# A change to a kernel

A Trainium2 kernel in Tile. Each change is traced through the code before it is run; then its result is given, and at the end why.

## The inputs

From the reference program:

~~~python
kernel_name = 'mk_cond_resid_d2_seqx_r8_4ef627'
~~~

The reference program's inputs, by name, type and shape:

~~~text
x: float32 [64, 32, 512]
itok_B_0_15: int32 [64]
itok_Bx16_0_63: int32 [64, 16]
itok_B_207_1644: int32 [64]
L0_cond_weights: float32 [16, 32, 32]
L1_cond_Wq: float32 [4096, 512]
L1_cond_Wk: float32 [1024, 512]
L1_cond_Wv: float32 [1024, 512]
L1_cond_Wo: float32 [512, 4096]
L1_cond_q_norm_w: float32 [128]
L1_cond_k_norm_w: float32 [128]
L1_cond_k_cache: float32 [64, 32, 8, 128]
L1_cond_v_cache: float32 [64, 32, 8, 128]
~~~

## The kernel

This version passes the check below.

~~~python
import math
from contextlib import ExitStack
import numpy as np
import concourse.bass as bass
import concourse.tile as tile
from concourse import mybir
from concourse.masks import make_identity
from concourse._compat import with_exitstack
F32 = mybir.dt.float32
I32 = mybir.dt.int32
AF = mybir.ActivationFunctionType
ALU = mybir.AluOpType
AX = mybir.AxisListType
PSUM = bass.MemoryType.PSUM
DRAM = bass.MemoryType.DRAM
P = 128
B, S, HID = 64, 32, 512
D, HQ, HK = 128, 32, 8
REP = HQ // HK
PAGES, PSIZE, NPP = 64, 32, 16
L = NPP * PSIZE
LK = L + S
NCOND = 16
BT = P // S
NT = B // BT
NHH = 2
GH = HK // NHH
QH = GH * REP
KC = HID // P
VC = L // P
THETA = 10000.0
EPS = 1e-6
SCALE = 1.0 / math.sqrt(D)
NEG = -1e30
PSLOT = P // PSIZE
TWO_PI = 2.0 * math.pi
C1 = 6.28125
C2 = float((np.float32(TWO_PI - C1).view(np.uint32) & np.uint32(0xFFFFF000)).view(np.float32))
C3 = TWO_PI - C1 - C2
ROUND = 12582912.0
PI_IN = 3.1415925
ZROW = PAGES * PSIZE
DIRECT = 2 * BT
PIECES = PAGES * PSIZE // P
WARM = 24
TRIG = 2
DEN_LOW, DEN_HIGH = 1e-15, 1e15
@with_exitstack
def cond_resid_paged_attention_kernel(
    ctx: ExitStack,
    tc: tile.TileContext,
    x: bass.AP,
    cond: bass.AP,
    lens: bass.AP,
    lens_row: bass.AP,
    pages: bass.AP,
    pages_v: bass.AP,
    w_cond: bass.AP,
    wq: bass.AP,
    wk: bass.AP,
    wv: bass.AP,
    wo: bass.AP,
    qn_w: bass.AP,
    kn_w: bass.AP,
    kt: bass.AP,
    vc: bass.AP,
    inv_freq: bass.AP,
    out: bass.AP,
):
    nc = tc.nc
    HD = D // 2
    const = ctx.enter_context(tc.tile_pool(name="const", bufs=1))
    dram = ctx.enter_context(tc.tile_pool(name="dram", bufs=1, space=DRAM))
    whole = ExitStack()
    whole.enter_context(tc.manual_schedule(engines={mybir.EngineType.SP}))
    opening = ExitStack()
    opening.enter_context(tc.manual_schedule())
    cond_sb = const.tile([P, NT], I32, tag="cond", name="cond_sb")
    nc.sync.dma_start(cond_sb, cond)
    lens_sb = const.tile([P, NT], I32, tag="lens", name="lens_sb")
    nc.scalar.dma_start(lens_sb, lens)
    freq = const.tile([P, HD], F32, tag="freq", name="freq")
    nc.scalar.dma_start(freq, inv_freq.partition_broadcast(P))
    norm_w = {}
    for name, src in (("q", qn_w), ("k", kn_w)):
        norm_w[name] = const.tile([P, D], F32, tag=f"norm_{name}", name=f"norm_{name}")
        nc.scalar.dma_start(norm_w[name], src.partition_broadcast(P))
    pages_sb = const.tile([B, NPP], I32, tag="pages", name="pages_sb")
    nc.scalar.dma_start(pages_sb, pages)
    lens_all_i = const.tile([P, B], I32, tag="lens_all_i", name="lens_all_i")
    nc.scalar.dma_start(lens_all_i, lens_row.partition_broadcast(P))
    part_i = const.tile([P, 1], I32, tag="part_i", name="part_i")
    nc.gpsimd.iota(part_i, pattern=[[0, 1]], base=0, channel_multiplier=1)
    ident = const.tile([P, P], F32, tag="ident", name="ident")
    make_identity(nc, ident)
    row_i = const.tile([P, 1], I32, tag="row_i", name="row_i")
    nc.vector.tensor_scalar(row_i, part_i, S - 1, None, ALU.bitwise_and)
    row = const.tile([P, 1], F32, tag="row", name="row")
    nc.vector.tensor_copy(row, row_i)
    cond_idx = const.tile([P, NT], I32, tag="cond_idx", name="cond_idx")
    nc.vector.tensor_scalar(cond_idx, cond_sb, float(S), row, ALU.mult, ALU.add)
    part = const.tile([P, 1], F32, tag="part", name="part")
    nc.vector.tensor_copy(part, part_i)
    v_idx = const.tile([P, B, VC], I32, tag="v_idx", name="v_idx")
    valid = const.tile([P, DIRECT, VC], F32, tag="valid", name="valid")
    v_row = const.tile([P, DIRECT * VC], I32, tag="v_row", name="v_row")
    pos = const.tile([P, NT], F32, tag="pos", name="pos")
    lens_all = const.tile([P, B], F32, tag="lens_all", name="lens_all")
    cos = const.tile([P, NT, HD], F32, tag="cos", name="cos")
    sin = const.tile([P, NT, HD], F32, tag="sin", name="sin")
    half_pi = const.tile([P, 1], F32, tag="half_pi", name="half_pi")
    minus_half = const.tile([P, GH], F32, tag="minus_half", name="minus_half")
    rden = const.tile([P, NHH * NT * BT, GH], F32, tag="rden", name="rden")
    key_no = {}
    def positions():
        nc.vector.memset(half_pi, math.pi / 2)
        nc.vector.memset(minus_half, -0.5)
        nc.vector.tensor_copy(pos, lens_sb)
        nc.vector.tensor_scalar(pos, pos, row, None, ALU.add)
    def angles(t0, tmp):
        t1 = t0 + TRIG
        n = TRIG * HD
        ang, turns, red = (tmp[:, i, :] for i in range(3))
        nc.vector.tensor_tensor(
            ang.rearrange("p (t f) -> p t f", f=HD),
            freq.unsqueeze(1).to_broadcast([P, TRIG, HD]),
            pos[:, t0:t1].unsqueeze(2).to_broadcast([P, TRIG, HD]),
            ALU.mult,
        )
        nc.vector.tensor_scalar(turns, ang, 1.0 / TWO_PI, ROUND, ALU.mult, ALU.add)
        nc.vector.tensor_scalar(turns, turns, ROUND, None, ALU.subtract)
        nc.vector.scalar_tensor_tensor(red, turns, -C1, ang, ALU.mult, ALU.add)
        nc.vector.scalar_tensor_tensor(red, turns, -C2, red, ALU.mult, ALU.add)
        nc.vector.scalar_tensor_tensor(red, turns, -C3, red, ALU.mult, ALU.add)
        nc.vector.tensor_scalar(red, red, PI_IN, -PI_IN, ALU.min, ALU.max)
        nc.scalar.activation(sin[:, t0:t1, :].rearrange("p t f -> p (t f)"), red, AF.Sin)
        nc.scalar.activation(turns, red, AF.Abs)
        nc.scalar.activation(
            cos[:, t0:t1, :].rearrange("p t f -> p (t f)"),
            turns,
            AF.Sin,
            bias=half_pi,
            scale=-1.0,
        )
    def keys_there(to, n):
        for c in range(VC):
            nc.vector.tensor_scalar(to[:, :, c], lens_all[:, 0:n], key_no[c], None, ALU.is_gt)
    def cached_rows(pages_at):
        row2 = const.tile([P, 1], F32, tag="row2", name="row2")
        nc.vector.tensor_scalar(row2, row, float(NHH), None, ALU.mult)
        nc.vector.tensor_scalar(
            v_row,
            pages_at[:, 0 : DIRECT * VC],
            float(PSIZE * NHH),
            row2,
            ALU.mult,
            ALU.add,
        )
        nc.vector.tensor_copy(lens_all, lens_all_i)
        for c in range(VC):
            key_no[c] = const.tile([P, 1], F32, tag=f"key{c}", name=f"key{c}")
            nc.vector.tensor_scalar_add(key_no[c], part, float(c * P))
        keys_there(valid, DIRECT)
    def table_rows(pages_at, there, at):
        keys_there(there.rearrange("p (b c) -> p b c", c=VC), B)
        past = const.tile([P, 1], F32, tag="past", name="past")
        nc.vector.tensor_scalar_add(past, row, -float(ZROW))
        nc.vector.tensor_scalar(at, pages_at, float(PSIZE), past, ALU.mult, ALU.add)
        nc.vector.tensor_tensor(at, at, there, ALU.mult)
        nc.vector.tensor_scalar_add(
            v_idx.rearrange("p b c -> p (b c)"), at, float(ZROW)
        )
    x1t_d = [
        dram.tile([P, KC * P], F32, tag=f"x1t_d{t}", name=f"x1t_d{t}") for t in range(NT)
    ]
    v_tab = [
        dram.tile([ZROW + 1, GH * (D + 1)], F32, tag=f"v_tab{hh}", name=f"v_tab{hh}")
        for hh in range(NHH)
    ]
    acc_d = [dram.tile([P, HID], F32, tag=f"acc_d{t}", name=f"acc_d{t}") for t in range(NT)]
    def run(exact):
        with ExitStack() as pools:
            steps_of(exact, pools)
    def steps_of(exact, pools):
        def pool(name, bufs, **kw):
            return pools.enter_context(
                tc.tile_pool(name=f"{name}_{int(exact)}", bufs=bufs, **kw)
            )
        wpool = pool("weights", 1)
        kv = pool("kv", 1 if exact else 2)
        act = pool("act", 2)
        work = pool("work", 2)
        small = pool("small", 4)
        if exact:
            ps_s = pool("ps_s", 1, space=PSUM)
            ps_t = pool("ps_t", 2, space=PSUM)
            ps_o = pool("ps_o", 2, space=PSUM)
            ps_p = pool("ps_p", 2, space=PSUM)
        else:
            ps_s = pool("ps_s", 2, space=PSUM)
            ps_o = pool("ps_o", 2, space=PSUM)
            ps_p = pool("ps_p", BT, space=PSUM)
        uid = f"x{int(exact)}"
        v_bufs = [
            wpool.tile([P, VC, GH, D + 1], F32, tag=f"v{i}", name=f"v{i}_{uid}")
            for i in range(2)
        ]
        vn_bufs = [
            wpool.tile([P, GH, D + 1], F32, tag=f"vn{i}", name=f"vn{i}_{uid}")
            for i in range(2)
        ]
        wt = {}
        def load_w(kind, hh, g=0):
            if kind == "q":
                src = wq[:, (hh * QH + g * REP) * D : (hh * QH + (g + 1) * REP) * D]
            elif kind == "o":
                src = wo[(hh * QH + g * REP) * D : (hh * QH + (g + 1) * REP) * D, :]
            else:
                src = (wk if kind == "k" else wv)[:, hh * GH * D : (hh + 1) * GH * D]
            t = wpool.tile(
                [P, 4, 512], F32, tag=f"w{kind}{g}", name=f"w{kind}{g}_{hh}_{uid}"
            )
            wt[kind, hh, g] = t
            if kind == "o" and not exact:
                src = src.rearrange("(h j p) e -> h p j e", h=REP, p=S)
                for h in range(REP):
                    nc.sync.dma_start(t[h * S : (h + 1) * S, :, :], src[h])
                return
            nc.sync.dma_start(t, src.rearrange("(c p) e -> p c e", p=P))
        def load_cond_weights(t):
            w_sel = work.tile([P, S], F32, tag="w_sel", name=f"w_sel_{t}_{uid}")
            nc.gpsimd.indirect_dma_start(
                out=w_sel,
                out_offset=None,
                in_=w_cond,
                in_offset=bass.IndirectOffsetOnAxis(ap=cond_idx[:, t : t + 1], axis=0),
            )
            return w_sel
        def load_x(t):
            xt = work.tile([P, HID], F32, tag="acc", name=f"xt_{t}_{uid}", bufs=3)
            nc.sync.dma_start(xt, x[t * P : (t + 1) * P, :])
            return xt, load_cond_weights(t)
        last_k = []
        def load_k(hh, b):
            k_raw = kv.tile([P, NPP, GH, PSIZE], F32, tag="k_t", name=f"k_t_{hh}_{b}_{uid}")
            with ExitStack() as order:
                if exact and last_k:
                    order.enter_context(tc.issue_after(last_k[0]))
                _, page = nc.values_load_multi_w_load_instructions(
                    pages_sb[b : b + 1, :],
                    engines=[mybir.EngineType.SP],
                    min_val=0,
                    max_val=PAGES - 1,
                    skip_runtime_bounds_check_because="a block table names pages of the cache",
                )
            for j in range(NPP):
                ins = nc.sync.dma_start(
                    k_raw[:, j, :, :].rearrange("p g r -> p (g r)"),
                    kt[hh, bass.ds(page[j], 1)].rearrange("o d e -> (o d) e"),
                )
            last_k[:] = [ins.ins]
            return k_raw
        def mask_v(b, c, raw):
            v_t, ok = v_bufs[b % 2], valid[:, b, c : c + 1]
            nc.vector.tensor_scalar(v_t[:, c, :, 0:D], raw, ok, None, ALU.mult)
            nc.vector.tensor_copy(v_t[:, c, :, D], ok.to_broadcast([P, GH]))
        def load_v(hh, b):
            v_t = v_bufs[b % 2]
            if not exact and not hh and b < DIRECT:
                if b < BT:
                    own = wpool.tile([P, VC, GH, D], F32, tag=f"wo{b}", name=f"raw_{b}")
                for c in range(VC):
                    if b < BT:
                        raw = own[:, c, :, :]
                    else:
                        raw = work.tile([P, GH, D], F32, tag="raw", name=f"raw_{b}_{c}")
                    nc.gpsimd.indirect_dma_start(
                        out=raw.rearrange("p g d -> p (g d)"),
                        out_offset=None,
                        in_=vc,
                        in_offset=bass.IndirectOffsetOnAxis(
                            ap=v_row[:, b * VC + c : b * VC + c + 1], axis=0
                        ),
                    )
                    if b:
                        mask_v(b, c, raw)
                return v_t if b else (v_t, own)
            for c in range(VC):
                nc.gpsimd.indirect_dma_start(
                    out=v_t[:, c, :, :].rearrange("p g d -> p (g d)"),
                    out_offset=None,
                    in_=v_tab[hh],
                    in_offset=bass.IndirectOffsetOnAxis(ap=v_idx[:, b, c : c + 1], axis=0),
                )
            return v_t
        staged = []
        def table_piece(hh, i):
            st = work.tile([P, GH, D + 1], F32, tag="raw", name=f"tab{hh}_{i}")
            nc.vector.memset(st[:, :, D : D + 1], 1.0)
            nc.sync.dma_start(
                st[:, :, 0:D],
                vc.rearrange("(p k h) (g d) -> h k p g d", p=P, h=NHH, g=GH)[hh, i],
            )
            staged.append((hh, i, st))
        def store_piece():
            hh, i, st = staged.pop()
            nc.sync.dma_start(
                v_tab[hh][0:ZROW, :].rearrange("(p k) e -> k p e", p=P)[i],
                st.rearrange("p g d -> p (g d)"),
            )
        def zero_row(hh):
            zeros = work.tile([1, GH * (D + 1)], F32, tag="raw", name=f"zeros{hh}")
            nc.vector.memset(zeros, 0.0)
            nc.sync.dma_start(v_tab[hh][ZROW : ZROW + 1, :], zeros)
        class Step:
            def __init__(self, n):
                self.n, self.hh, self.t = n, n // NT, n % NT
                self.name = f"{n}_{uid}"
                self.qt = {}
        def x1_a(st, mix=True):
            nonlocal x_next
            t = st.t
            if st.hh:
                st.acc = work.tile([P, HID], F32, tag="acc", name=f"acc_{st.name}", bufs=3)
                nc.sync.dma_start(st.acc, acc_d[t])
                st.x1t = work.tile([P, KC, P], F32, tag="x1t", name=f"x1t_{st.name}", bufs=1)
                nc.sync.dma_start(st.x1t.rearrange("p c q -> p (c q)"), x1t_d[t])
                return
            st.acc, w_sel = x_next
            st.bd = bd = work.tile([P, P], F32, tag="bd", name=f"bd_{st.name}")
            nc.gpsimd.memset(bd, 0.0)
            for i in range(BT):
                blk = slice(i * S, (i + 1) * S)
                nc.vector.tensor_copy(bd[blk, blk], w_sel[blk, :])
            if mix:
                x1_c(st)
            if t + 1 < NT and exact:
                x_next = load_x(t + 1)
        def x1_c(st):
            pm = ps_p.tile([P, 512], F32, tag="pp", name=f"pmix_{st.name}")
            nc.tensor.matmul(pm, st.bd, st.acc, start=True, stop=True)
            nc.vector.tensor_tensor(st.acc, pm, st.acc, ALU.add)
        def x1_b(st):
            if st.hh:
                return
            pm = ps_p.tile([P, KC, P], F32, tag="pp", name=f"px1t_{st.name}")
            for c in range(KC):
                nc.tensor.transpose(pm[:, c, :], st.acc[:, c * P : (c + 1) * P], ident)
            st.x1t = work.tile([P, KC, P], F32, tag="x1t", name=f"x1t_{st.name}", bufs=1)
            nc.scalar.copy(st.x1t, pm)
            nc.sync.dma_start(x1t_d[st.t], st.x1t.rearrange("p c q -> p (c q)"))
        def rot_tables(st):
            st.rot = {}
            c, s = cos[:, st.t, :], sin[:, st.t, :]
            for name, w in norm_w.items():
                cw = work.tile(
                    [P, 2, HD],
                    F32,
                    tag=f"cw_{name}",
                    name=f"cw_{name}_{st.name}",
                    bufs=1,
                )
                sw = work.tile(
                    [P, 2, HD],
                    F32,
                    tag=f"sw_{name}",
                    name=f"sw_{name}_{st.name}",
                    bufs=1,
                )
                w1, w2 = w[:, 0:HD], w[:, HD:D]
                nc.gpsimd.tensor_tensor(cw[:, 0, :], w1, c, ALU.mult)
                nc.gpsimd.tensor_tensor(cw[:, 1, :], w2, c, ALU.mult)
                nc.vector.scalar_tensor_tensor(
                    sw[:, 0, :], w2, -1.0, s, ALU.mult, ALU.mult
                )
                nc.gpsimd.tensor_tensor(sw[:, 1, :], w1, s, ALU.mult)
                st.rot[name] = cw, sw
        def project(st, w, name):
            pp = ps_p.tile([P, 512], F32, tag="pp", name=name)
            for c in range(KC):
                nc.tensor.matmul(
                    pp, st.x1t[:, c, :], w[:, c, :], start=(c == 0), stop=(c == KC - 1)
                )
            return pp
        def norm_rope(st, pp, name, kind):
            cw, sw = st.rot[kind]
            p4 = pp.rearrange("p (h e f) -> p h e f", h=4, e=2)
            sq = work.tile([P, 4, D], F32, tag="w2", name=f"sq_{name}", bufs=1)
            nc.scalar.activation(
                sq.rearrange("p h d -> p (h d)"), pp, AF.Square, scale=1.0 / math.sqrt(D)
            )
            ms = small.tile([P, 4], F32, tag="ms", name=f"ms_{name}")
            nc.vector.tensor_reduce(ms, sq, AX.X, ALU.add)
            nc.vector.tensor_scalar_add(ms, ms, EPS)
            rs = small.tile([P, 4], F32, tag="rs", name=f"rs_{name}")
            nc.gpsimd.tensor_tensor(rs, ms, minus_half, ALU.pow)
            r = work.tile([P, 4, 2, HD], F32, tag="w1", name=f"rope_{name}")
            u = work.tile([P, 4, 2, HD], F32, tag="w2", name=f"ropeu_{name}", bufs=1)
            nc.vector.tensor_tensor(
                r.rearrange("p h e f -> p h (e f)"),
                pp.rearrange("p (h d) -> p h d", h=4),
                cw.rearrange("p e f -> p (e f)").unsqueeze(1).to_broadcast([P, 4, D]),
                ALU.mult,
            )
            for e in range(2):
                nc.vector.tensor_tensor(
                    u[:, :, e, :],
                    p4[:, :, 1 - e, :],
                    sw[:, e, :].unsqueeze(1).to_broadcast([P, 4, HD]),
                    ALU.mult,
                )
            nc.vector.tensor_tensor(r, r, u, ALU.add)
            rd = r.rearrange("p h e f -> p h (e f)")
            nc.vector.tensor_tensor(
                rd, rd, rs.unsqueeze(2).to_broadcast([P, 4, D]), ALU.mult
            )
            return rd
        def transposed(rd, name):
            pt = ps_p.tile([P, 4, P], F32, tag="pp", name=f"pt_{name}")
            for h in range(4):
                nc.tensor.transpose(pt[:, h, :], rd[:, h, :], ident)
            return pt
        def k_a(st):
            if st.n or exact:
                rot_tables(st)
            name = f"k_{st.name}"
            pp = project(st, wt["k", st.hh, 0], f"pp_{name}")
            st.k_rope = norm_rope(st, pp, name, "k")
        def k_b(st):
            pt = transposed(st.k_rope, f"k_{st.name}")
            st.kn = act.tile([P, GH, P], F32, tag="kn", name=f"kn_{st.name}")
            nc.scalar.copy(st.kn, pt)
        def v_a(st):
            pp = project(st, wt["v", st.hh, 0], f"pp_v_{st.name}")
            st.vn = vn_bufs[st.n % 2]
            nc.scalar.copy(st.vn[:, :, 0:D], pp.rearrange("p (g d) -> p g d", g=GH))
        def q_a(st, g):
            name = f"q_{st.name}_{g}"
            pp = project(st, wt["q", st.hh, g], f"pp_{name}")
            st.qt[g] = norm_rope(st, pp, name, "q")
        def q_b(st, g):
            pt = transposed(st.qt[g], f"q_{st.name}_{g}")
            qt = act.tile([P, BT, REP, S], F32, tag=f"qt{g}", name=f"qt_{st.name}_{g}")
            nc.scalar.copy(
                qt.rearrange("p b h s -> p h b s"),
                pt.rearrange("p h (b s) -> p h b s", b=BT),
            )
            st.qt[g] = qt
        def out_proj(st):
            po = ps_p.tile([P, HID], F32, tag="pp", name=f"pout_{st.name}")
            for i in range(QH):
                nc.tensor.matmul(
                    po,
                    st.ot[:, i, :],
                    wt["o", st.hh, i // 4][:, i % 4, :],
                    start=(i == 0),
                    stop=(i == QH - 1),
                )
            nc.vector.tensor_tensor(st.acc, po, st.acc, ALU.add)
            if exact or st is steps[-1]:
                store(st)
        def store(st):
            nc.sync.dma_start(
                out[st.t * P : (st.t + 1) * P, :] if st.hh else acc_d[st.t], st.acc
            )
        def new_ot(st):
            st.ot = act.tile([P, QH, P], F32, tag="ot", name=f"ot_{st.name}", bufs=1)
        class Batch:
            def __init__(self, st, bt):
                self.st, self.bt = st, bt
                self.n = st.n * BT + bt
                self.name = f"{st.name}_{bt}"
                self.b = st.t * BT + bt
                self.k_raw = load_k(st.hh, self.b)
                self.k, self.pr = {}, {}
            def load_values(self):
                self.v_t = load_v(self.st.hh, self.b)
        last = {}
        def queries(ba, g):
            return ba.st.qt[g][:, ba.bt].rearrange("p h s -> p (h s)")
        def head_keys(ba, g):
            k = work.tile([P, NPP, PSIZE], F32, tag="kh", name=f"kh_{ba.name}_{g}", bufs=4)
            last["dve"] = nc.vector.tensor_copy(k, ba.k_raw[:, :, g, :]).ins
            ba.k[g] = k.rearrange("p j r -> p (j r)")
        def scores(ba, g):
            ps = ps_s.tile([P, VC, P], F32, tag="ps", name=f"ps_{ba.name}_{g}")
            for c in range(VC):
                nc.tensor.matmul(
                    ps[:, c, :],
                    ba.k[g][:, c * P : (c + 1) * P],
                    queries(ba, g),
                    start=True,
                    stop=True,
                )
            pr = work.tile([P, VC, P], F32, tag="pr", name=f"pr_{ba.name}_{g}", bufs=3)
            last["act"] = nc.scalar.activation(pr, ps, AF.Exp, scale=SCALE).ins
            ba.pr[g] = pr
        def new_scores(st):
            ps = ps_p.tile([P, GH, P], F32, tag="pp", name=f"psn_{st.name}")
            for g in range(GH):
                for bt in range(BT):
                    own = slice(bt * S, (bt + 1) * S)
                    nc.tensor.matmul(
                        ps[own, g, :],
                        st.kn[:, g, own],
                        st.qt[g][:, bt].rearrange("p h s -> p (h s)"),
                        start=True,
                        stop=True,
                    )
            st.pn = work.tile([P, GH, P], F32, tag="pn", name=f"pn_{st.name}", bufs=1)
            nc.scalar.activation(st.pn, ps, AF.Exp, scale=SCALE)
        def new_values(st, g0):
            if g0 == 0:
                st.nv = work.tile(
                    [P, BT, GH, D + 1], F32, tag="nv", name=f"nv_{st.name}", bufs=1
                )
            pv = [
                ps_p.tile([P, 2, D + 1], F32, tag="pp", name=f"pnv_{st.name}_{g0}_{bt}")
                for bt in range(BT)
            ]
            for i in range(2):
                for bt in range(BT):
                    own = slice(bt * S, (bt + 1) * S)
                    nc.tensor.matmul(
                        pv[bt][:, i, :],
                        st.pn[own, g0 + i, :],
                        st.vn[own, g0 + i, :],
                        start=True,
                        stop=True,
                    )
            for bt in range(BT):
                nc.scalar.copy(st.nv[:, bt, g0 : g0 + 2, :], pv[bt])
        def values(ba, g):
            if g % 2 == 0:
                ba.po = ps_o.tile([P, 2, D + 1], F32, tag="po", name=f"po_{ba.name}_{g}")
            for c in range(VC):
                nc.tensor.matmul(
                    ba.po[:, g % 2, :],
                    ba.pr[g][:, c, :],
                    ba.v_t[:, c, g, :],
                    start=(c == 0),
                    stop=(c == VC - 1),
                )
            if g == 0:
                ba.o = work.tile([P, GH, D], F32, tag="o", name=f"o_{ba.name}", bufs=1)
            if g % 2:
                both = slice(g - 1, g + 1)
                t = ba.st.nv[:, ba.bt, both, :]
                nc.vector.tensor_tensor(t, ba.po, t, ALU.add)
                rd = rden[:, ba.n, both]
                nc.vector.reciprocal(rd, t[:, :, D])
                nc.vector.tensor_tensor(
                    ba.o[:, both, :],
                    t[:, :, 0:D],
                    rd.unsqueeze(2).to_broadcast([P, 2, D]),
                    ALU.mult,
                )
        def turn(ba):
            nc.vector.transpose(
                ba.st.ot[:, :, ba.bt * S : (ba.bt + 1) * S],
                ba.o.rearrange("p g (j d) -> p (g j) d", d=S),
            )
        def exact_batch(ba, key_no):
            st, bt = ba.st, ba.bt
            ba.load_values()
            vn_b = kv.tile([S, GH, D + 1], F32, tag="vn_b", name=f"vn_b_{ba.name}")
            nc.gpsimd.dma_start(vn_b, st.vn[bt * S : (bt + 1) * S, :, :])
            mask = kv.tile([P, LK], F32, tag="mask", name=f"mask_{ba.name}")
            nc.vector.tensor_scalar(
                mask, key_no, lens_all[:, ba.b : ba.b + 1], NEG, ALU.is_ge, ALU.mult
            )
            for g in range(GH):
                name = f"{ba.name}_{g}"
                q = queries(ba, g)
                ps = ps_s.tile([P, LK], F32, tag="ps", name=f"ps_{name}")
                nc.tensor.matmul(
                    ps[:, 0:L], q, ba.k_raw[:, :, g, :], start=True, stop=True
                )
                nc.tensor.matmul(
                    ps[:, L:LK],
                    q,
                    st.kn[:, g, bt * S : (bt + 1) * S],
                    start=True,
                    stop=True,
                )
                p = work.tile([P, LK], F32, tag="sm", name=f"sm_{name}")
                nm = small.tile([P, 1], F32, tag="nm", name=f"nm_{name}")
                nc.vector.tensor_tensor_reduce(
                    p, ps, mask, -SCALE, 3.0e38, ALU.add, ALU.min, nm
                )
                den = small.tile([P, 1], F32, tag="den", name=f"den_{name}")
                nc.scalar.activation(p, p, AF.Exp, bias=nm, scale=-1.0, accum_out=den)
                rd = small.tile([P, 1], F32, tag="rd", name=f"rd_{name}")
                nc.vector.reciprocal(rd, den)
                nc.vector.tensor_scalar(p, p, rd, None, ALU.mult)
                pt = ps_t.tile([P, VC, P], F32, tag="pt", name=f"ppt_{name}")
                for c in range(VC):
                    nc.tensor.transpose(pt[:, c, :], p[:, c * P : (c + 1) * P], ident)
                po = ps_o.tile([P, 2, P], F32, tag="po", name=f"po_{name}")
                nc.tensor.transpose(po[0:S, 1, :], p[:, L:LK], ident)
                pts = work.tile([P, VC + 1, P], F32, tag="pts", name=f"pts_{name}")
                nc.scalar.copy(pts[:, 0:VC, :], pt)
                nc.scalar.copy(pts[0:S, VC, :], po[0:S, 1, :])
                o = po[:, 0, :]
                for c in range(VC):
                    nc.tensor.matmul(
                        o, ba.v_t[:, c, g, 0:D], pts[:, c, :], start=(c == 0), stop=False
                    )
                nc.tensor.matmul(
                    o, vn_b[:, g, 0:D], pts[0:S, VC, :], start=False, stop=True
                )
                nc.vector.tensor_copy(
                    st.ot[:, g * REP : (g + 1) * REP, bt * S : (bt + 1) * S],
                    o.rearrange("p (h s) -> p h s", h=REP),
                )
        steps = [Step(n) for n in range(NHH * NT)]
        x_next = load_x(0)
        if exact:
            nc.gpsimd.memset(vn_bufs[0], 0.0)
            nc.gpsimd.memset(vn_bufs[1], 0.0)
            key_no = wpool.tile([P, LK], F32, tag="key_no", name="key_no")
            key_no_i = work.tile([P, LK], I32, tag="sm", name="key_no_i")
            nc.gpsimd.iota(key_no_i, pattern=[[1, LK]], base=0, channel_multiplier=0)
            nc.vector.tensor_copy(key_no, key_no_i)
            nc.vector.memset(key_no[:, L:LK], -1e9)
            for st in steps:
                if st.t == 0:
                    load_w("k", st.hh)
                    load_w("v", st.hh)
                    for g in range(GH):
                        load_w("q", st.hh, g)
                        load_w("o", st.hh, g)
                x1_a(st)
                x1_b(st)
                k_a(st)
                k_b(st)
                v_a(st)
                for g in range(GH):
                    q_a(st, g)
                    q_b(st, g)
                new_ot(st)
                for bt in range(BT):
                    exact_batch(Batch(st, bt), key_no)
                out_proj(st)
            return
        first, second = steps[0:2]
        load_w("q", 0, 0)
        load_w("k", 0)
        load_w("v", 0)
        load_w("q", 0, 1)
        batch = Batch(first, 0)
        load_w("q", 0, 2)
        x_second = load_x(1)
        load_w("q", 0, 3)
        later = Batch(first, 1)
        warm = ps_p.tile([P, P], F32, tag="pp", name="warm")
        for _ in range(WARM):
            nc.tensor.matmul(warm, ident, ident, start=True, stop=True)
        pages_at = work.tile([P, B * VC], I32, tag="pr", name="pages_at", bufs=3)
        nc.scalar.dma_start(pages_at, pages_v)
        positions()
        trig = work.tile([P, 3, TRIG * HD], F32, tag="trig", name="trig0", bufs=1)
        angles(0, trig)
        x1_a(first, mix=False)
        x1_c(first)
        x1_b(first)
        rot_tables(first)
        cached_rows(pages_at)
        nc.vector.memset(vn_bufs[0][:, :, D : D + 1], 1.0)
        nc.vector.memset(vn_bufs[1][:, :, D : D + 1], 1.0)
        trig = work.tile([P, 3, TRIG * HD], F32, tag="trig", name="trig1", bufs=1)
        angles(TRIG, trig)
        rows_at = work.tile([P, 2, B * VC], F32, tag="pr", name="rows_at", bufs=3)
        table_rows(pages_at, rows_at[:, 0, :], rows_at[:, 1, :])
        q_a(first, 0)
        k_a(first)
        batch.v_t, raw = load_v(0, 0)
        head_keys(batch, 0)
        head_keys(batch, 1)
        v_a(first)
        head_keys(batch, 2)
        head_keys(batch, 3)
        q_a(first, 1)
        q_b(first, 0)
        k_b(first)
        x_next = x_second
        x1_a(second, mix=False)
        for c in range(VC):
            mask_v(0, c, raw[:, c, :, :])
        q_a(first, 2)
        scores(batch, 0)
        q_a(first, 3)
        q_b(first, 1)
        scores(batch, 1)
        values(batch, 0)
        x1_c(second)
        q_b(first, 2)
        scores(batch, 2)
        x1_b(second)
        head_keys(later, 0)
        head_keys(later, 1)
        v_a(second)
        q_b(first, 3)
        scores(batch, 3)
        new_scores(first)
        later.load_values()
        new_values(first, 0)
        values(batch, 1)
        new_values(first, 2)
        head_keys(later, 2)
        head_keys(later, 3)
        values(batch, 2)
        opening.close()
        def pieces(st):
            do = {
                0: (x1_a,),
                2: (x1_b,),
                4: (k_a, (q_a, 0)),
                5: ((q_a, 1),),
                6: (v_a, k_b, (q_b, 0)),
                8: ((q_a, 2), (q_b, 1)),
                10: ((q_a, 3), (q_b, 2)),
                13: ((q_b, 3),),
            }
            if st is second:
                do[6] = (k_b, (q_b, 0))
            return do
        valued, turned = (batch, GH - 1), batch
        new_ot(first)
        batch, later = later, Batch(first, 2)
        x_next = load_x(2)
        i_table = 0
        for st in steps:
            if st.n:
                new_ot(st)
            ahead = steps[st.n + 1] if st.n + 1 < len(steps) else None
            fill = pieces(ahead) if ahead else {}
            for bt in range(0 if st.n else 1, BT):
                this = batch
                for g in range(GH):
                    slot = bt * GH + g
                    scores(this, g)
                    if slot == 0:
                        new_scores(st)
                    if slot in (1, 2):
                        new_values(st, 2 * (slot - 1))
                    for piece in fill.get(slot, ()):
                        if isinstance(piece, tuple):
                            piece[0](ahead, piece[1])
                        else:
                            piece(ahead)
                    if slot == 3:
                        out_proj(steps[st.n - 1])
                        if st.n + 1 < NT // TRIG:
                            tmp = work.tile(
                                [P, 3, TRIG * HD], F32, tag="trig", name=f"trig_{st.n}", bufs=1
                            )
                            with tc.issue_after(last["dve"]), tc.issue_after(last["act"]):
                                angles((st.n + 1) * TRIG, tmp)
                    if slot == 5 and st.n:
                        store(steps[st.n - 1])
                    if slot == 6 and 0 < st.n and st.n + 2 < NT:
                        x_next = load_x(st.n + 2)
                    for i in range(len(staged)):
                        store_piece()
                    if st.n < 2 and i_table < PIECES and g != 2:
                        table_piece(0, i_table)
                        i_table += 1
                    if 4 <= st.n < 12 and slot in (5, 9):
                        table_piece(1, 2 * (st.n - 4) + slot // 8)
                    if st.n in (1, 12) and slot == 11:
                        zero_row(st.n // 12)
                    if st.n in (0, NT) and slot in (12, 13, 14, 15):
                        load_w("o", st.hh, slot - 12)
                    if st.t == NT - 2 and st.hh + 1 < NHH:
                        if slot == 11:
                            load_w("k", st.hh + 1)
                            load_w("v", st.hh + 1)
                        if slot in (12, 13):
                            for i in range(2):
                                load_w("q", st.hh + 1, 2 * (slot - 12) + i)
                    if valued is not None:
                        values(*valued)
                    valued = this, g
                    if g == 1 and turned is not None:
                        turn(turned)
                    if later is not None:
                        head_keys(later, g)
                        if g == 2:
                            later.load_values()
                turned = this
                batch, later = later, None
                n = st.n * BT + bt + 2
                if n < NHH * NT * BT:
                    later = Batch(steps[n // BT], n % BT)
        values(*valued)
        turn(turned)
        out_proj(steps[-1])
        rd = rden.rearrange("p n g -> p (n g)")
        good = work.tile([P, NHH * NT * BT * GH], F32, tag="w1", name="good")
        nc.vector.tensor_scalar(good, rd, DEN_LOW, None, ALU.is_ge)
        nc.vector.scalar_tensor_tensor(good, rd, DEN_HIGH, good, ALU.is_le, ALU.mult)
        count = small.tile([P, 1], F32, tag="ms", name="count")
        nc.vector.tensor_reduce(count, good, AX.X, ALU.add)
        ones = small.tile([P, 1], F32, tag="rs", name="ones")
        nc.vector.memset(ones, 1.0)
        pc = ps_p.tile([1, 1], F32, tag="pp", name="pcount")
        nc.tensor.matmul(pc, count, ones, start=True, stop=True)
        nc.vector.tensor_scalar(
            redo, pc, float(P * NHH * NT * BT * GH), None, ALU.not_equal
        )
    redo = const.tile([1, 1], I32, tag="redo", name="redo")
    run(False)
    whole.close()
    again = nc.values_load(redo[0:1, 0:1])
    with tc.If(again > 0):
        run(True)
def _laid_out(i):
    c = np.ascontiguousarray
    by_token = lambda a: c(np.repeat(a, S).reshape(NT, P).T)
    bt = i["itok_Bx16_0_63"]
    return {
        "x": c(i["x"]).reshape(B * S, HID),
        "cond": by_token(i["itok_B_0_15"]),
        "lens": by_token(i["itok_B_207_1644"]),
        "lens_row": c(i["itok_B_207_1644"]).reshape(1, B),
        "pages": c(bt),
        "pages_v": c(np.repeat(bt.reshape(B * VC, PSLOT), PSIZE, axis=1).T),
        "w_cond": c(i["L0_cond_weights"]).reshape(NCOND * S, S),
        "wq": c(i["L1_cond_Wq"].T),
        "wk": c(i["L1_cond_Wk"].T),
        "wv": c(i["L1_cond_Wv"].T),
        "wo": c(i["L1_cond_Wo"].T),
        "qn_w": c(i["L1_cond_q_norm_w"]).reshape(1, D),
        "kn_w": c(i["L1_cond_k_norm_w"]).reshape(1, D),
        "kt": c(
            i["L1_cond_k_cache"]
            .reshape(PAGES, PSIZE, NHH, GH, D)
            .transpose(2, 0, 4, 3, 1)
        ).reshape(NHH, PAGES, D, GH * PSIZE),
        "vc": c(i["L1_cond_v_cache"]).reshape(PAGES * PSIZE * NHH, GH * D),
        "inv_freq": (THETA ** (-np.arange(0, D, 2) / D)).astype(np.float32).reshape(1, D // 2),
    }
def kernel(**inputs):
    import concourse.bacc as _bacc
    from concourse.bass_utils import run_bass_kernel_spmd as _run
    nc = _bacc.Bacc("TRN2", target_bir_lowering=False, num_devices=1)
    arrays, args = {}, []
    for name, a in _laid_out({k: np.asarray(v) for k, v in inputs.items()}).items():
        arrays[f"in_{name}_dram"] = a
        args.append(
            nc.dram_tensor(
                f"in_{name}_dram", a.shape, mybir.dt.from_np(a.dtype), kind="ExternalInput"
            ).ap()
        )
    args.append(nc.dram_tensor("out_0_dram", (B * S, HID), F32, kind="ExternalOutput").ap())
    with tile.TileContext(nc) as tc:
        cond_resid_paged_attention_kernel(tc, *args)
    r = _run(nc, [arrays], core_ids=[0])
    return r.results[0]["out_0_dram"].reshape(B, S, HID)
~~~

## The check

Each version is built for the chip and then run in the instruction-level simulator with its race detector on. The run must end, and the outputs must be finite and agree with the reference within bounds. A version can fail by a data race, a semaphore race, a deadlock, NaN or inf, wrong values, a read of memory that it has not written, or a refusal by the build. The simulator fills memory that was never written with NaN and refuses most reads of bytes that still belong to an earlier tile. Tile gives a tile its slot at its first write; tiles of one tag take their slots in the order in which the code first writes them, while other ready work may be reordered; a deadlock over slots is found when the kernel is built. The race detector takes semaphore waits and drains, with what follows from them, as order. Queue order serves between TensorE's matmuls and transposes, except in the row-tile case below; on another engine it does not order a compute instruction's write after an earlier compute instruction's read, whatever the distance. It also counts as data races, when nothing orders them, two engines on one PSUM bank and 32-partition quadrant, reads included; two matmuls from different row tiles of one tiling mode into one bank and quadrant; and two Pool instructions in which different Q7 cores both read or both write the same 16 partitions, the cores being counted from each operand's start partition. A wait on an engine's compute instruction covers its earlier compute instructions. Most reads of SBUF or PSUM bytes last written under another tensor's name are refused, padding included.

## Change 1, to the kernel above

~~~diff
--- before.py
+++ after.py
@@ -40,8 +40,8 @@
 ROUND = 12582912.0
 PI_IN = 3.1415925
 ZROW = PAGES * PSIZE
-DIRECT = 2 * BT
-PIECES = PAGES * PSIZE // P
+DIRECT = BT + 2
+PARTS = 4
 WARM = 24
 TRIG = 2
 DEN_LOW, DEN_HIGH = 1e-15, 1e15
@@ -110,6 +110,7 @@
     sin = const.tile([P, NT, HD], F32, tag="sin", name="sin")
     half_pi = const.tile([P, 1], F32, tag="half_pi", name="half_pi")
     minus_half = const.tile([P, GH], F32, tag="minus_half", name="minus_half")
+    table_one = const.tile([P, ZROW // P * GH], F32, tag="table_one", name="table_one")
     rden = const.tile([P, NHH * NT * BT, GH], F32, tag="rden", name="rden")
     key_no = {}
     def positions():
@@ -209,6 +210,7 @@
             wpool.tile([P, GH, D + 1], F32, tag=f"vn{i}", name=f"vn{i}_{uid}")
             for i in range(2)
         ]
+        last = {}
         wt = {}
         def load_w(kind, hh, g=0):
             if kind == "q":
@@ -260,9 +262,12 @@
                 )
             last_k[:] = [ins.ins]
             return k_raw
-        def mask_v(b, c, raw):
+        def mask_v(b, c, raw, eng=None):
             v_t, ok = v_bufs[b % 2], valid[:, b, c : c + 1]
-            nc.vector.tensor_scalar(v_t[:, c, :, 0:D], raw, ok, None, ALU.mult)
+            if eng is nc.scalar:
+                nc.scalar.activation(v_t[:, c, :, 0:D], raw, AF.Copy, scale=ok)
+            else:
+                nc.vector.tensor_scalar(v_t[:, c, :, 0:D], raw, ok, None, ALU.mult)
             nc.vector.tensor_copy(v_t[:, c, :, D], ok.to_broadcast([P, GH]))
         def load_v(hh, b):
             v_t = v_bufs[b % 2]
@@ -282,9 +287,9 @@
                             ap=v_row[:, b * VC + c : b * VC + c + 1], axis=0
                         ),
                     )
-                    if b:
+                    if b >= BT:
                         mask_v(b, c, raw)
-                return v_t if b else (v_t, own)
+                return v_t if b >= BT else (v_t, own)
             for c in range(VC):
                 nc.gpsimd.indirect_dma_start(
                     out=v_t[:, c, :, :].rearrange("p g d -> p (g d)"),
@@ -293,20 +298,18 @@
                     in_offset=bass.IndirectOffsetOnAxis(ap=v_idx[:, b, c : c + 1], axis=0),
                 )
             return v_t
-        staged = []
-        def table_piece(hh, i):
-            st = work.tile([P, GH, D + 1], F32, tag="raw", name=f"tab{hh}_{i}")
-            nc.vector.memset(st[:, :, D : D + 1], 1.0)
+        def table_ones(hh):
             nc.sync.dma_start(
-                st[:, :, 0:D],
-                vc.rearrange("(p k h) (g d) -> h k p g d", p=P, h=NHH, g=GH)[hh, i],
-            )
-            staged.append((hh, i, st))
-        def store_piece():
-            hh, i, st = staged.pop()
+                v_tab[hh][0:ZROW, :].rearrange("(p k) (g e) -> p k g e", p=P, g=GH)[
+                    :, :, :, D : D + 1
+                ],
+                table_one.rearrange("p (k g e) -> p k g e", g=GH, e=1),
+            )
+        def table_part(hh, i):
+            rows = slice(i * ZROW // PARTS, (i + 1) * ZROW // PARTS)
             nc.sync.dma_start(
-                v_tab[hh][0:ZROW, :].rearrange("(p k) e -> k p e", p=P)[i],
-                st.rearrange("p g d -> p (g d)"),
+                v_tab[hh][rows, :].rearrange("n (g e) -> n g e", g=GH)[:, :, 0:D],
+                vc.rearrange("(n h) (g d) -> h n g d", h=NHH, g=GH)[hh, rows],
             )
         def zero_row(hh):
             zeros = work.tile([1, GH * (D + 1)], F32, tag="raw", name=f"zeros{hh}")
@@ -393,7 +396,7 @@
             nc.vector.tensor_reduce(ms, sq, AX.X, ALU.add)
             nc.vector.tensor_scalar_add(ms, ms, EPS)
             rs = small.tile([P, 4], F32, tag="rs", name=f"rs_{name}")
-            nc.gpsimd.tensor_tensor(rs, ms, minus_half, ALU.pow)
+            last["pool"] = nc.gpsimd.tensor_tensor(rs, ms, minus_half, ALU.pow).ins
             r = work.tile([P, 4, 2, HD], F32, tag="w1", name=f"rope_{name}")
             u = work.tile([P, 4, 2, HD], F32, tag="w2", name=f"ropeu_{name}", bufs=1)
             nc.vector.tensor_tensor(
@@ -421,7 +424,7 @@
                 nc.tensor.transpose(pt[:, h, :], rd[:, h, :], ident)
             return pt
         def k_a(st):
-            if st.n or exact:
+            if st.n > 1 or exact:
                 rot_tables(st)
             name = f"k_{st.name}"
             pp = project(st, wt["k", st.hh, 0], f"pp_{name}")
@@ -475,12 +478,18 @@
                 self.k, self.pr = {}, {}
             def load_values(self):
                 self.v_t = load_v(self.st.hh, self.b)
-        last = {}
+                if isinstance(self.v_t, tuple):
+                    self.v_t, raw = self.v_t
+                    for c in range(VC):
+                        mask_v(self.b, c, raw[:, c, :, :])
         def queries(ba, g):
             return ba.st.qt[g][:, ba.bt].rearrange("p h s -> p (h s)")
-        def head_keys(ba, g):
+        def head_keys(ba, g, eng=None):
             k = work.tile([P, NPP, PSIZE], F32, tag="kh", name=f"kh_{ba.name}_{g}", bufs=4)
-            last["dve"] = nc.vector.tensor_copy(k, ba.k_raw[:, :, g, :]).ins
+            if eng is nc.scalar:
+                nc.scalar.copy(k, ba.k_raw[:, :, g, :])
+            else:
+                last["dve"] = nc.vector.tensor_copy(k, ba.k_raw[:, :, g, :]).ins
             ba.k[g] = k.rearrange("p j r -> p (j r)")
         def scores(ba, g):
             ps = ps_s.tile([P, VC, P], F32, tag="ps", name=f"ps_{ba.name}_{g}")
@@ -646,16 +655,20 @@
         first, second = steps[0:2]
         load_w("q", 0, 0)
         load_w("k", 0)
-        load_w("v", 0)
         load_w("q", 0, 1)
         batch = Batch(first, 0)
         load_w("q", 0, 2)
+        load_w("v", 0)
+        load_w("q", 0, 3)
         x_second = load_x(1)
-        load_w("q", 0, 3)
         later = Batch(first, 1)
-        warm = ps_p.tile([P, P], F32, tag="pp", name="warm")
-        for _ in range(WARM):
-            nc.tensor.matmul(warm, ident, ident, start=True, stop=True)
+        table_ones(0)
+        def keep_warm(n):
+            warm = ps_p.tile([P, P], F32, tag="pp", name="warm")
+            for _ in range(n):
+                nc.tensor.matmul(warm, ident, ident, start=True, stop=True)
+        nc.gpsimd.memset(table_one, 1.0)
+        keep_warm(WARM)
         pages_at = work.tile([P, B * VC], I32, tag="pr", name="pages_at", bufs=3)
         nc.scalar.dma_start(pages_at, pages_v)
         positions()
@@ -663,47 +676,48 @@
         angles(0, trig)
         x1_a(first, mix=False)
         x1_c(first)
+        keep_warm(6)
         x1_b(first)
+        keep_warm(4)
         rot_tables(first)
         cached_rows(pages_at)
         nc.vector.memset(vn_bufs[0][:, :, D : D + 1], 1.0)
         nc.vector.memset(vn_bufs[1][:, :, D : D + 1], 1.0)
         trig = work.tile([P, 3, TRIG * HD], F32, tag="trig", name="trig1", bufs=1)
         angles(TRIG, trig)
-        rows_at = work.tile([P, 2, B * VC], F32, tag="pr", name="rows_at", bufs=3)
-        table_rows(pages_at, rows_at[:, 0, :], rows_at[:, 1, :])
+        batch.v_t, raw = load_v(0, 0)
         q_a(first, 0)
         k_a(first)
-        batch.v_t, raw = load_v(0, 0)
-        head_keys(batch, 0)
-        head_keys(batch, 1)
-        v_a(first)
-        head_keys(batch, 2)
-        head_keys(batch, 3)
+        for g in range(GH):
+            head_keys(batch, g, nc.scalar)
+        rot_tables(second)
         q_a(first, 1)
         q_b(first, 0)
+        scores(batch, 0)
+        for c in range(VC):
+            mask_v(0, c, raw[:, c, :, :], nc.scalar)
+        q_a(first, 2)
         k_b(first)
         x_next = x_second
         x1_a(second, mix=False)
-        for c in range(VC):
-            mask_v(0, c, raw[:, c, :, :])
-        q_a(first, 2)
-        scores(batch, 0)
-        q_a(first, 3)
+        v_a(first)
         q_b(first, 1)
         scores(batch, 1)
         values(batch, 0)
-        x1_c(second)
+        q_a(first, 3)
         q_b(first, 2)
         scores(batch, 2)
+        head_keys(later, 0, nc.scalar)
+        head_keys(later, 1, nc.scalar)
+        x1_c(second)
         x1_b(second)
-        head_keys(later, 0)
-        head_keys(later, 1)
+        rows_at = work.tile([P, 2, B * VC], F32, tag="w1", name="rows_at")
+        table_rows(pages_at, rows_at[:, 0, :], rows_at[:, 1, :])
+        later.load_values()
         v_a(second)
         q_b(first, 3)
         scores(batch, 3)
         new_scores(first)
-        later.load_values()
         new_values(first, 0)
         values(batch, 1)
         new_values(first, 2)
@@ -714,7 +728,7 @@
         def pieces(st):
             do = {
                 0: (x1_a,),
-                2: (x1_b,),
+                3: (x1_b,),
                 4: (k_a, (q_a, 0)),
                 5: ((q_a, 1),),
                 6: (v_a, k_b, (q_b, 0)),
@@ -729,7 +743,6 @@
         new_ot(first)
         batch, later = later, Batch(first, 2)
         x_next = load_x(2)
-        i_table = 0
         for st in steps:
             if st.n:
                 new_ot(st)
@@ -761,15 +774,14 @@
                         store(steps[st.n - 1])
                     if slot == 6 and 0 < st.n and st.n + 2 < NT:
                         x_next = load_x(st.n + 2)
-                    for i in range(len(staged)):
-                        store_piece()
-                    if st.n < 2 and i_table < PIECES and g != 2:
-                        table_piece(0, i_table)
-                        i_table += 1
-                    if 4 <= st.n < 12 and slot in (5, 9):
-                        table_piece(1, 2 * (st.n - 4) + slot // 8)
-                    if st.n in (1, 12) and slot == 11:
-                        zero_row(st.n // 12)
+                    if st.n == 0 and slot in (4, 5, 6, 7):
+                        table_part(0, slot - 4)
+                    if st.n == 5 and slot == 5:
+                        table_ones(1)
+                    if 6 <= st.n < 10 and slot == 5:
+                        table_part(1, st.n - 6)
+                    if st.n in (0, 10) and slot == 8:
+                        zero_row(st.n // 10)
                     if st.n in (0, NT) and slot in (12, 13, 14, 15):
                         load_w("o", st.hh, slot - 12)
                     if st.t == NT - 2 and st.hh + 1 < NHH:
@@ -787,7 +799,8 @@
                     if later is not None:
                         head_keys(later, g)
                         if g == 2:
-                            later.load_values()
+                            with tc.issue_after(last["pool"]):
+                                later.load_values()
                 turned = this
                 batch, later = later, None
                 n = st.n * BT + bt + 2
~~~

### Trace

1. Hunks in order.
 - `DIRECT` goes from 8 to 6, and `PARTS = 4` replaces `PIECES`. `valid` becomes [P,6,4] and `v_row` [P,24].
 - `table_one` is a new const tile, [P,64] fp32.
 - `last` moves to the top of `steps_of`.
 - `mask_v` gains a ScalarE branch.
 - `load_v`'s branch under `not exact and not hh` returns the pair `(v_t, own)` for every b below 4.
 - `table_ones` and `table_part` replace the staged SBUF pieces. They write `v_tab` columns D and 0:D.
 - `norm_rope` records `last["pool"]`, and `k_a` builds rotation tables only for `st.n > 1 or exact`.
 - `load_values` masks a returned pair, and `head_keys` gains a ScalarE branch.
 - The opening is reordered: weight loads, `table_ones(0)`, `keep_warm`, `rot_tables(second)`, `rows_at` on tag "w1".
 - `pieces` moves `x1_b` to slot 3.
 - Table writes and zero rows get new slots.
 - The batch loop wraps `later.load_values()` in `issue_after`.

2. `DIRECT = 6`: does any batch read the table before it is written? Batch 1 loads in the opening. In step 0, batches 2, 3 and 4 load at slots 6, 10 and 14. Batch 5 loads in step 1 at slot 2, and batch 6, the first table reader, at slot 6. The parts are written in step 0 at slots 4 to 7 and the zero row at slot 8. Parts cover rows 0..511, 512..1023, 1024..1535 and 1536..2047, and the zero row is 2048. Step 0 starts at bt=1, so slot 4 exists. For hh=1 the ones come at step 5, the parts at steps 6 to 9 and the zero row at step 10; the first reader is in step 15. Program order covers all of these.

3. Shapes. `table_one` viewed as "p (k g e)" with g=4, e=1 gives k=16. The DRAM side, (p k)=2048 with p=128, also gives k=16, so the shapes agree. It makes 8192 four-byte runs, 512 per engine, far below 65,535. `table_part` moves [512,4,128] from DRAM to DRAM with equal shapes on both sides.

4. Who writes `table_one` before `table_ones(0)` reads it? The opening reads `later = Batch(first, 1)`, then `table_ones(0)`, then the `keep_warm` definition, and only then `nc.gpsimd.memset(table_one, 1.0)`. No other line writes that tile. In code order the DMA therefore reads a tile with no write yet, and so no slot yet. The dependency recorded is the memset after the read, not the read after the memset. This is a fault. Met in simulation it would be a read of unwritten memory. Whether the builder refuses it earlier is not shown.

5. `mask_v` on ScalarE uses `AF.Copy` with `scale=ok`, a [P,1] SBUF operand. The Trainium skill's ScalarE page allows a per-partition pointer scale, and input and output are both in SBUF. The `v_t` ones column is still written on VectorE. Legal.

6. `load_values`: `own` for b=1 to 3 uses tags wo1 to wo3, 4·4·128·4 = 8192 bytes, the same as a [P,4,512] weight tile. `load_w("o", 0, g)` comes at slots 12 to 15, after the loads at slots 6 and 10 and their masks. The weight tiles follow in code order, so those slots are free in time.

7. `rows_at` under "w1" is 2·256·4 = 2048 bytes; a rope tile is 4·2·64·4 = 2048. That tag has two buffers. By the time `rows_at` is first written, q_a(first,3) has been issued, and it needs the slot of q_a(first,1)'s rope, already consumed by `q_b(first, 1)`. The q_a(first,2) rope, whose slot `rows_at` takes, is read by `q_b(first, 2)`, issued before it. No circle here. `v_a(second)` uses no w1.

8. `rot_tables(second)` in the opening. Its tiles are tags `cw_q`, `sw_q`, `cw_k`, `sw_k`, each with `bufs=1`, and no hunk alters those lines. The first set was written by `rot_tables(first)`. Who still reads it? `norm_rope` takes `cw, sw = st.rot[kind]`, and the code order is:
 `q_a(first, 0)`, `k_a(first)`, four `head_keys`, `rot_tables(second)`, `q_a(first, 1)`, and later `q_a(first, 2)` and `q_a(first, 3)`.
 So three projections of `first` read the first `cw_q` and `sw_q` after the second set is to be written into the only slot.

9. Can that be satisfied? The second `cw_q` begins with `nc.gpsimd.tensor_tensor(cw[:, 0, :], w1, c, ALU.mult)` on Pool. It gets its slot only after the last access of the first `cw_q`, the VectorE multiply in q_a(first,3). The second `sw_q` write, on VectorE, likewise waits for q_a(first,3)'s multiplies by `sw`. Those multiplies are VectorE instructions written later than that `sw` write. The opening runs under `tc.manual_schedule()` for all engines, left only at `opening.close()`, so each engine keeps the written order. VectorE then stands at the second `sw_q` write, waiting for a release that needs instructions behind it on its own queue. Pool stands in the same way, ahead of q_a(first,1)'s `ALU.pow`.

10. Could reordering break the circle? Outside the opening, ready work may be moved ahead, and q_a(first,1) does not depend on the second tables. Inside it the manual schedule removes that freedom. Before the change, the second tables were built by `k_a(second)` at slot 4 of step 0, after all four q_a(first) and outside the opening, which gave an acyclic order. The removed `st.n` condition took that order away, so the circle stands.

11. Remaining places. `keep_warm` tiles on tag "pp" are only written by TensorE and have four buffers. `last["pool"]` is set by the q_a calls of the opening before the loop uses it. `k_a` for n > 1 still builds tables after the previous step's queries. `scores(batch, 0)` needs qt[0] from `q_b(first, 0)` and the ScalarE key copy, both earlier. `x1_b` at slot 3 still precedes `k_a` at slot 4. `v_a(first)` precedes `new_values(first, 0)`.

12. Ranking. Two faults stand: the read of `table_one` before its memset, and the single-slot circle on the rotation tables. The circle is closed on every order the opening permits, and a deadlock over slots is found at the build, before any simulated read. The early read would be the finding if the builder checked it while the code is traced, or if the manual order were looser than its name. The forecast is a deadlock over the `cw`/`sw` slots, with the unwritten `table_one` second.

Verdict before the run: it deadlocks (chance of passing: 3 in 100).

### Result

The version deadlocked.

~~~text
DeadlockException: Deadlock detected!
Tile w_sel_3_x0_1725 (needed by I-1728, InstDMACopy from kernel.py::234) is waiting for a slot of tag 'w_sel' of pool 'work_0' (bufs=2); all of that tag's slots are held by w_sel_1_x0_237, w_sel_2_x0_796.
Tile cw_q_1_x0_464 (needed by I-466, InstTensorTensor from kernel.py::374) is waiting for a slot of tag 'cw_q' of pool 'work_0' (bufs=1); all of that tag's slots are held by cw_q_0_x0_364.
Tile sw_q_1_x0_465 (needed by I-468, InstTensorScalarPtr from kernel.py::376) is waiting for a slot of tag 'sw_q' of pool 'work_0' (bufs=1); all of that tag's slots are held by sw_q_0_x0_365.
If the tiles on a line above must be live at the same time, raise bufs= for their tag or give some of them another tag.
  line 870, in kernel: with tile.TileContext(nc) as tc:
~~~

## Trying a fix

Steps 8 and 9 found it: cw_q_1 (464) and sw_q_1 (465), of rot_tables(second), wait with bufs=1 on cw_q_0 (364) and sw_q_0 (365), which q_a(first, 3) still needs. The w_sel line is likely backlog. Step 4's late table_one memset is mended too.

~~~diff
--- before.py
+++ after.py
@@ -663,4 +663,5 @@
         x_second = load_x(1)
         later = Batch(first, 1)
+        nc.gpsimd.memset(table_one, 1.0)
         table_ones(0)
         def keep_warm(n):
@@ -668,5 +669,4 @@
             for _ in range(n):
                 nc.tensor.matmul(warm, ident, ident, start=True, stop=True)
-        nc.gpsimd.memset(table_one, 1.0)
         keep_warm(WARM)
         pages_at = work.tile([P, B * VC], I32, tag="pr", name="pages_at", bufs=3)
@@ -691,5 +691,4 @@
         for g in range(GH):
             head_keys(batch, g, nc.scalar)
-        rot_tables(second)
         q_a(first, 1)
         q_b(first, 0)
@@ -706,4 +705,5 @@
         values(batch, 0)
         q_a(first, 3)
+        rot_tables(second)
         q_b(first, 2)
         scores(batch, 2)
~~~

After q_a(first, 3) every read of the first tables precedes their rewrite, and k_a(second) still follows. No space is added; bufs=2 would cost 2048 bytes per partition where a count leaves only a few hundred. The memset now precedes its reader, with no wait leading back to SP. The main risk is a fault hidden by the deadlock, such as the opening's "pr" or "w1" slots, which recount without a circle. Chance of passing: 85 in 100.

The patched version passed the check.

The run confirms that both moves together pass the check; the patched version was not run on a chip. The patch cures the slot circle and keeps the second tables in the opening; with one slot, the second `cw_q` and `sw_q` could not be built before the reads in `q_a(first, 3)` in any case. The memset move gives `table_ones(0)` its producer, but no run tested that hunk alone, so it is not proven. Its wait does reach SP: on Pool the memset stands behind the `w_sel` loads of `load_x(0)` and `load_x(1)`, which need `cond_idx` and so the load of `cond_sb`. That load stands ahead of `table_ones(0)` on SP, so no circle forms.

## Why change 1 failed

In a manually ordered block, a one-slot tag can be refilled only where no reader of its previous tile has to wait, on its own queue or through what it needs, for the refill or for an instruction behind the refill on its engine. This follows from slot release and the fixed engine order of `tc.manual_schedule()`. Before the change, `k_a` built the second step's tables in step 0, outside the opening and after the first step's queries, which kept the order acyclic.

On a chip. The build stops while the instructions are being ordered, so no program exists and nothing reaches a chip.

The trace in hindsight. The forecast was right. Steps 8 and 9 decided it: three later projections read a one-slot tag under a fixed engine order. Step 4's second fault, `table_ones(0)` reading `table_one` before its memset, is mended in the patched version; what it alone would report is not run. Step 10's last sentence names the wrong line: the condition in `k_a` became `st.n > 1`, which only drops the build in `k_a(second)`, while the circle comes from the added call `rot_tables(second)`.

To carry over. When a call that fills tiles of a `bufs=1` tag is moved earlier inside a manually ordered block, list every later reader of the previous tile and check that none stands behind the new write on the same engine, or waits, through other engines, for an instruction that does.
